# A change to a kernel

A Trainium2 kernel in Tile for eight cores. Each change is traced through the code before it is run; then its result is given, and at the end why.

## The inputs

From the reference program:

~~~python
kernel_name = 'mk_adaln_d1_jaxref_r4_a2eb44'
~~~

The reference program's inputs, by name, type and shape, before any split over the cores:

~~~text
L0_attn_x: bfloat16 [8, 1024, 256]
L0_attn_wq: bfloat16 [256, 256]
L0_attn_aq: bfloat16 [16, 256]
L0_attn_bq: bfloat16 [256, 16]
L0_attn_wk: bfloat16 [256, 256]
L0_attn_ak: bfloat16 [16, 256]
L0_attn_bk: bfloat16 [256, 16]
L0_attn_wv: bfloat16 [256, 256]
L0_attn_av: bfloat16 [16, 256]
L0_attn_bv: bfloat16 [256, 16]
L0_attn_wo: bfloat16 [256, 256]
L0_attn_ao: bfloat16 [16, 256]
L0_attn_bo: bfloat16 [256, 16]
L0_ffn_Wg: bfloat16 [4, 256]
L0_ffn_bg: bfloat16 [4]
L0_ffn_Wi: bfloat16 [1024, 256]
L0_ffn_Wo: bfloat16 [256, 1024]
L0_ffn_A: bfloat16 [4, 4, 256]
L0_ffn_B: bfloat16 [4, 1024, 4]
L0_c: bfloat16 [8, 256]
L0_wmod: bfloat16 [256, 1536]
~~~

## The kernel

This version passes the check below.

~~~python
import concourse.bass as bass
from concourse import mybir
BF = mybir.dt.bfloat16
F32 = mybir.dt.float32
ALU = mybir.AluOpType
AF = mybir.ActivationFunctionType
AX = mybir.AxisListType
PSUM = bass.MemoryType.PSUM
CW = 256
ORDER = (1, 2, 0, 3)
FIN = [(2, 3), (4, 5), (0, 1), (6,), (7,)]
SHIFT = 24.0
HIGH = 100.0
LOW = 46.0
LAG = 2
SLACK = 0.6
def input_shard_spec():
    b = ("core_a", "core_b", "hbm")
    return {"L0_attn_x": (b, None, None), "L0_c": (b, None)}
def kernel(tc, ins, outs):
    nc = tc.nc
    out = outs[0]
    x = ins["L0_attn_x"]
    ctxs = []
    def pool(*a, **k):
        p = tc.tile_pool(*a, **k)
        ctxs.append(p)
        return p.__enter__()
    cst = pool(name="cst", bufs=1)
    big = pool(name="big", bufs=1)
    wk_ = pool(name="work", bufs=3)
    pp = pool(name="pp", bufs=16)
    ps_c = pool(name="ps_c", bufs=1, space=PSUM)
    ps_a = pool(name="ps_a", bufs=7, space=PSUM)
    pe_cols = [0]
    def width(o):
        n = 1
        for d in o.shape[1:]:
            n *= d
        return n
    now = [0.0]
    free = {}
    step_end = [0.0]
    RATE = {"dve": (0.07, 1.0e-3), "pool": (0.15, 2.5e-3), "act": (0.06, 0.85e-3)}
    class Eng:
        def __init__(self, eng, key):
            self.eng, self.key = eng, key
        def __getattr__(self, name):
            f = getattr(self.eng, name)
            def call(*a, **k):
                o = a[0] if a else k["out"]
                n = width(a[1]) if name in ("tensor_reduce", "bn_stats") else width(o)
                b, r = RATE[self.key]
                if n <= 64:
                    b = max(b, 0.17)
                i = a[1] if len(a) > 1 else k.get("in_")
                if self.key == "dve" and name in ("tensor_copy", "tensor_scalar") and o.dtype == BF and i.dtype == BF:
                    r *= 0.55
                free[self.key] = max(free.get(self.key, 0.0), now[0]) + b + r * n
                step_end[0] = max(step_end[0], free[self.key])
                return f(*a, **k)
            return call
    VE, GE, AE = Eng(nc.vector, "dve"), Eng(nc.gpsimd, "pool"), Eng(nc.scalar, "act")
    def mm(o, **k):
        pe_cols[0] += width(o)
        return nc.tensor.matmul(o, **k)
    def tr(o, i, idn):
        pe_cols[0] += width(o)
        return nc.tensor.transpose(o, i, idn)
    xs = big.tile([128, 8, 256], BF, name="xs")
    def ldx(a, b):
        nc.sync.dma_start(out=xs[:, a:b, :], in_=x[:, a * 128:b * 128].rearrange("o (t p) d -> p (o t) d", p=128))
    c2 = cst.tile([2, 128], BF, name="c2")
    wmod = big.tile([128, 2, 1536], BF, name="wmod")
    wsrc = ins["L0_wmod"].rearrange("(k p) n -> p k n", p=128)
    wraw = {n: big.tile([128, 2, 256], BF, name="w" + n) for n in "qkvo"}
    Aall = cst.tile([128, 256], BF, name="Aall")
    Ball = cst.tile([128, 2, 4, 32], BF, name="Ball")
    warm = cst.tile([1, 8], F32, name="warm")
    ones = cst.tile([128, 512], BF, name="ones")
    ident = cst.tile([128, 128], BF, name="ident")
    zer = cst.tile([128, 240], BF, name="zer")
    VE.memset(zer[:], 0.0)
    VE.memset(Ball[:], 0.0)
    VE.memset(warm[:], 0.0)
    VE.memset(ones[:], 1.0)
    VE.memset(Aall[:], 0.0)
    nc.gpsimd.affine_select(out=ident[:], in_=ones[:, 0:128], compare_op=ALU.is_equal, fill=0.0, base=0,
                            pattern=[[-1, 128]], channel_multiplier=1)
    def lda(n, eng):
        i = "qkvo".index(n)
        eng.dma_start(out=Aall[32 * i:32 * i + 16, :], in_=ins["L0_attn_a" + n][:, :])
    def ldb(n, eng):
        i = "qkvo".index(n)
        eng.dma_start(out=Ball[:, :, i, 0:16], in_=ins["L0_attn_b" + n].rearrange("(t p) r -> p t r", p=128))
    def ldw(n):
        nc.sync.dma_start(out=wraw[n][:], in_=ins["L0_attn_w" + n].rearrange("(t p) d -> p t d", p=128))
    ldx(2, 4)
    nc.sync.dma_start(out=c2[:], in_=ins["L0_c"].rearrange("o (k p) -> (o k) p", k=2))
    ldb("q", nc.scalar)
    ldb("k", nc.scalar)
    AE.activation(warm[:], warm[:], AF.Exp)
    ldb("v", nc.scalar)
    ldb("o", nc.scalar)
    nc.sync.dma_start(out=wmod[:, :, 0:512], in_=wsrc[:, :, 0:512])
    ldw("q")
    lda("q", nc.sync)
    ldw("k")
    lda("k", nc.sync)
    ldx(0, 2)
    ldw("v")
    lda("v", nc.sync)
    ldx(4, 8)
    lda("o", nc.sync)
    ldw("o")
    nc.sync.dma_start(out=wmod[:, :, 512:1536], in_=wsrc[:, :, 512:1536])
    WiS = big.tile([128, 8, 256], BF, name="WiS")
    nc.sync.dma_start(out=WiS[:], in_=ins["L0_ffn_Wi"].rearrange("(p j) d -> p j d", j=8))
    WoS = big.tile([128, 2, 1024], BF, name="WoS")
    nc.sync.dma_start(out=WoS[:], in_=ins["L0_ffn_Wo"].rearrange("(t p) f -> p t f", p=128))
    GA = cst.tile([128, 256], BF, name="GA")
    nc.gpsimd.memset(GA[:], 0.0)
    nc.sync.dma_start(out=GA[0:4, :], in_=ins["L0_ffn_Wg"][:, :])
    nc.sync.dma_start(out=GA[4:20, :], in_=ins["L0_ffn_A"].rearrange("e r d -> (e r) d"))
    Bf = cst.tile([128, 4, 8, 4], BF, name="Bf")
    nc.sync.dma_start(out=Bf[:], in_=ins["L0_ffn_B"].rearrange("e (p j) r -> p e j r", j=8))
    bgb = cst.tile([128, 4], BF, name="bgb")
    nc.sync.dma_start(out=bgb[:], in_=ins["L0_ffn_bg"][:].partition_broadcast(128))
    pj = cst.tile([128, 4], F32, name="pj")
    pmask = cst.tile([128, 2], F32, name="pmask")
    nc.gpsimd.memset(pj[:], 1.0)
    nc.gpsimd.affine_select(out=pj[:], in_=pj[:], pattern=[[-32, 4]], compare_op=ALU.is_ge, fill=0.0, base=0,
                            channel_multiplier=1)
    nc.gpsimd.affine_select(out=pj[:], in_=pj[:], pattern=[[32, 4]], compare_op=ALU.is_ge, fill=0.0, base=15,
                            channel_multiplier=-1)
    VE.tensor_reduce(pmask[:, 0:1], pj[:], AX.X, ALU.add)
    VE.tensor_scalar(pmask[:, 1:2], pmask[:, 0:1], -1.0, 1.0, ALU.mult, ALU.add)
    inj = cst.tile([128, 2], F32, name="inj")
    ij = cst.tile([128, 2, 4], F32, name="ij")
    nc.gpsimd.memset(ij[:], 1.0)
    nc.gpsimd.affine_select(out=ij[:], in_=ij[:], pattern=[[16, 2], [-32, 4]], compare_op=ALU.is_equal, fill=0.0, base=-16,
                            channel_multiplier=1)
    VE.tensor_reduce(inj[:], ij[:], AX.X, ALU.add)
    injq = cst.tile([128, 2], F32, name="injq")
    VE.tensor_scalar(injq[:], inj[:], -4.0 * SHIFT, None, ALU.mult)
    notinj = cst.tile([128, 2], F32, name="notinj")
    VE.tensor_scalar(notinj[:], inj[:], -1.0, 1.0, ALU.mult, ALU.add)
    bo = cst.tile([128, 2, 16], BF, name="bo")
    nc.gpsimd.memset(bo[:], 1.0)
    nc.gpsimd.affine_select(out=bo[:], in_=bo[:], pattern=[[128, 2], [-16, 16]], compare_op=ALU.is_ge, fill=0.0, base=0,
                            channel_multiplier=1)
    nc.gpsimd.affine_select(out=bo[:], in_=bo[:], pattern=[[-128, 2], [16, 16]], compare_op=ALU.is_ge, fill=0.0, base=15,
                            channel_multiplier=-1)
    neg = cst.tile([128, 128], BF, name="neg")
    nc.gpsimd.memset(neg[:], -1e30)
    nc.gpsimd.affine_select(out=neg[:], in_=neg[:], pattern=[[1, 128]], compare_op=ALU.is_ge, fill=0.0, base=-1,
                            channel_multiplier=-1)
    negT = cst.tile([128, 128], BF, name="negT")
    nc.gpsimd.memset(negT[:], -1e30)
    nc.gpsimd.affine_select(out=negT[:], in_=negT[:], pattern=[[-1, 128]], compare_op=ALU.is_ge, fill=0.0, base=-1,
                            channel_multiplier=1)
    mn = cst.tile([128, 2, 2, 128], BF, name="mn")
    nc.gpsimd.memset(mn[:], 0.0)
    thr = cst.tile([128, 4, 4], F32, name="thr")
    VE.memset(thr[:], 1.2e-38)
    for e in range(1, 4):
        VE.memset(thr[:, e, 0:e], 0.0)
    mhalf = cst.tile([128, 2], F32, name="mhalf")
    VE.memset(mhalf[:], -0.5)
    Vc = [big.tile([128, 2, 16, 17], BF, name=f"V{c}") for c in range(4)]
    lo_t = [cst.tile([128, len(f), 128], BF, name=f"lo{i}") for i, f in enumerate(FIN)]
    Bp2 = [cst.tile([128, 8, 128], BF, name=f"Bp2{i}") for i in range(2)]
    sT = cst.tile([128, 2, 2], BF, name="sT")
    def mk_silu():
        th = cst.tile([2, 128], F32, name="th")
        AE.activation(th[:], c2[:], AF.Tanh, scale=0.5)
        sl = cst.tile([2, 128], F32, name="sl")
        VE.scalar_tensor_tensor(sl[:], th[:], 1.0, c2[:], ALU.add, ALU.mult)
        sl2 = cst.tile([2, 2, 128], BF, name="sl2")
        VE.tensor_scalar(sl2[:, 0, :], sl[:], 0.5, None, ALU.mult)
        VE.scalar_tensor_tensor(sl2[:, 1, :], sl[:], 0.5, sl2[:, 0, :], ALU.mult, ALU.subtract)
        sT_ps = ps_a.tile([128, 4], BF, name="sT_ps", tag="a")
        for hl in range(2):
            tr(sT_ps[:, 2 * hl:2 * hl + 2], sl2[:, hl, :], ident[0:2, 0:2])
        VE.tensor_copy(sT[:], sT_ps[:].rearrange("p (a b) -> p a b", a=2))
    modc = cst.tile([128, 8], F32, name="modc")
    def mod_cols(first, col0):
        ps = ps_a.tile([128, 4], F32, name="modps", tag="a")
        for jj in range(2):
            for dt in range(2):
                for k in range(2):
                    for hl in range(2):
                        mm(ps[:, 2 * jj + dt:2 * jj + dt + 1],
                                         lhsT=wmod[:, k, (first + jj) * 256 + dt * 128:(first + jj) * 256 + dt * 128 + 128],
                                         rhs=sT[:, hl, k:k + 1], start=(k + hl == 0), stop=(k + hl == 2))
        VE.tensor_copy(modc[:, col0:col0 + 2], ps[:, 0:2])
        VE.tensor_scalar(modc[:, col0 + 2:col0 + 4], ps[:, 2:4], 1.0, None, ALU.add)
    hT = big.tile([128, 2, 1024], BF, name="hT")
    h2T = big.tile([128, 2, 1024], BF, name="h2T")
    x2 = big.tile([128, 8, 256], F32, name="x2")
    def ln_stats(src, ts):
        n = len(ts)
        mv = wk_.tile([128, 2, 2], F32, name="mv", bufs=4)
        for i, t in enumerate(ts):
            st = wk_.tile([128, 6], F32, name="st", bufs=4)
            VE.bn_stats(st[:], src[:, t, :])
            VE.bn_aggr(mv[:, i, :], st[:])
        ve = wk_.tile([128, 2], F32, name="ve", bufs=4)
        GE.tensor_scalar(ve[:, 0:n], mv[:, 0:n, 1], 1.0, 1e-5, ALU.mult, ALU.add)
        rs = wk_.tile([128, 2], F32, name="rs", bufs=4)
        GE.tensor_tensor(rs[:, 0:n], ve[:, 0:n], mhalf[:, 0:n], ALU.pow)
        return mv, rs
    def ln_norm(src, ts, mv, rs):
        xn = wk_.tile([128, 2, 256], BF, name="xn", bufs=4)
        for i, t in enumerate(ts):
            VE.tensor_scalar(xn[:, i, :], src[:, t, :], mv[:, i, 0:1], rs[:, i:i + 1], ALU.subtract, ALU.mult)
        return xn
    def ln_tr(xn, ts, dst, mcol, act=False):
        n = len(ts)
        if act:
            pst = [ps_a.tile([128, 256], BF, name="lnps", tag="a") for _ in range(2)]
        else:
            ps = ps_a.tile([128, 2, 256], BF, name="lnps", tag="a")
            pst = [ps[:, dt] for dt in range(2)]
        for dt in range(2):
            for i in range(n):
                tr(pst[dt][:, i * 128:(i + 1) * 128], xn[:, i, dt * 128:(dt + 1) * 128], ident[:])
        for dt in range(2):
            sc, bi = modc[:, mcol + 2 + dt:mcol + 3 + dt], modc[:, mcol + dt:mcol + dt + 1]
            o = dst[:, dt, ts[0] * 128:(ts[-1] + 1) * 128]
            if act and dt == 1:
                AE.activation(o, pst[dt][:, 0:128 * n], AF.Identity, scale=sc, bias=bi)
            else:
                VE.tensor_scalar(o, pst[dt][:, 0:128 * n], sc, bi, ALU.mult, ALU.add)
    Bt = cst.tile([128, 256], BF, name="Bt")
    WT = {}
    def mk_bt(lo, hi):
        bt_ps = ps_a.tile([128, 256], BF, name="bt_ps", tag="a")
        for ot in range(2):
            tr(bt_ps[lo:hi, ot * 128:(ot + 1) * 128],
                                Ball[:, ot, lo // 32:hi // 32].rearrange("p a b -> p (a b)"), ident[:])
        AE.mul(Bt[lo:hi], bt_ps[lo:hi], 1.0 / 16.0)
    def mkw(n):
        i = "qkvo".index(n)
        ps = ps_a.tile([128, 2, 256], F32, name="wps", tag="a")
        for dt in range(2):
            for ot in range(2):
                mm(ps[:, dt, ot * 128:(ot + 1) * 128], lhsT=wraw[n][:, ot, dt * 128:(dt + 1) * 128],
                                 rhs=ident[:], start=(dt + ot == 0), stop=False)
        for dt in range(2):
            mm(ps[:, dt, :], lhsT=Aall[32 * i:32 * i + 16, dt * 128:(dt + 1) * 128],
                             rhs=Bt[32 * i:32 * i + 16, :], start=False, stop=(dt == 1))
        WT[n] = big.tile([128, 2, 256], BF, name="WT" + n)
        return ps
    kX01 = [big.tile([128, 2, 512], BF, name=f"kX01{i}") for i in range(2)]
    kXc = {c: [big.tile([128, 2, 256], BF, name=f"kX{c}{i}") for i in range(2)] for c in (2, 3)}
    qXc = [[big.tile([128, 2, 256], BF, name=f"qX{c}{i}") for i in range(2)] for c in range(4)]
    def kx(par, kb):
        if kb < 4:
            return kX01[par][:, :, kb * 128:(kb + 1) * 128]
        return kXc[kb // 2][par][:, :, (kb % 2) * 128:(kb % 2 + 1) * 128]
    def qx(par, t):
        return qXc[t // 2][par][:, :, (t % 2) * 128:(t % 2 + 1) * 128]
    def proj_mm(p, n, mt, cols):
        for k in range(2):
            mm(p, lhsT=WT[n][:, k, mt * 128:(mt + 1) * 128], rhs=hT[:, k, cols], start=(k == 0), stop=(k == 1))
    def proj_v(c, act=False):
        p = ps_a.tile([128, 2, 256], F32, name="vp", tag="a")
        for mt in range(2):
            for k in range(2):
                mm(p[:, mt, :], lhsT=hT[:, k, c * CW + mt * 128:c * CW + (mt + 1) * 128],
                   rhs=WT["v"][:, k, :], start=(k == 0), stop=(k == 1))
        o, i = Vc[c][:, :, :, 0:16], p[:].rearrange("p t (h d) -> p t h d", d=16)
        if act:
            AE.copy(o, i)
        else:
            VE.tensor_copy(o, i)
    def split(dst, src, ic, eng):
        for par in range(2):
            eng.tensor_scalar(dst[par][:], src[:], pmask[:, par:par + 1], ic[:, par:par + 1], ALU.mult, ALU.add)
    def proj_f(n, c, act=False):
        p = ps_a.tile([128, 2, 256], F32, name=n + "p", tag="a")
        for mt in range(2):
            proj_mm(p[:, mt, :], n, mt, slice(c * CW, (c + 1) * CW))
        f = wk_.tile([128, 2, 256], BF, name=n + "f", bufs=2)
        if act:
            g = wk_.tile([128, 2, 256], BF, name="s" + n, bufs=2)
            AE.copy(f[:], p[:])
            AE.activation(g[:], p[:], AF.Square)
            return f, g
        VE.tensor_copy(f[:], p[:])
        g = wk_.tile([128, 2, 256], BF, name="s" + n, bufs=2)
        GE.tensor_tensor(g[:], f[:], f[:], ALU.mult)
        return f, g
    def g_exact(t):
        mx = wk_.tile([128, 4, 4], F32, name="mx")
        for kb in [t] + list(range(t)):
            for jp in (0, 2):
                ps = [ps_a.tile([128, 4, 128], F32, name="Sn", tag="a") for _ in range(2)]
                if kb == t:
                    for p in ps:
                        mm(p[:], lhsT=ident[:], rhs=neg[:].unsqueeze(1).to_broadcast([128, 4, 128]), start=True, stop=False,
                           skip_group_check=True)
                for mt in range(2):
                    for par in range(2):
                        for j in (jp, jp + 1):
                            r = slice(32 * j, 32 * j + 32)
                            nc.tensor.matmul(ps[j - jp][:, 2 * mt + par, :], lhsT=qx(par, t)[r, mt, :],
                                             rhs=kx(par, kb)[r, mt, :], start=(kb != t), stop=True, skip_group_check=True)
                for j in (jp, jp + 1):
                    if kb == t:
                        VE.tensor_reduce(mx[:, j, :], ps[j - jp][:], AX.X, ALU.max)
                    else:
                        m2 = wk_.tile([128, 4], F32, name="m2")
                        VE.tensor_reduce(m2[:], ps[j - jp][:], AX.X, ALU.max)
                        VE.tensor_tensor(mx[:, j, :], mx[:, j, :], m2[:], ALU.max)
                yield
        set_nat(mx, 0.0)
        yield
        set_rows(t, ps_a.tile([128, 2, 2, 128], BF, name="mnT", tag="a"))
        yield
    def set_nat(mx, back):
        for par in range(2):
            o = mn[:, par].rearrange("p m (j r) -> p m j r", r=32)[:, :, :, 16 * (1 - par)]
            VE.tensor_scalar(o, mx[:].rearrange("p j (m r) -> p m j r", r=2)[:, :, :, par], back, -1.0,
                                    ALU.add, ALU.mult)
    def set_rows(t, ps):
        for par in range(2):
            for mt in range(2):
                tr(ps[:, par, mt, :], mn[:, par, mt, :], ident[:])
        for par in range(2):
            VE.scalar_tensor_tensor(qx(par, t), qx(par, t), notinj[:, par:par + 1], ps[:, par], ALU.mult, ALU.add)
    def exact_fallback(t, banks, trb):
        mx = wk_.tile([128, 4, 4], F32, name="mx")
        md = wk_.tile([128, 4, 4], F32, name="md")
        n = (t + 1) * 128
        for j in range(4):
            r = slice(32 * j, 32 * j + 32)
            for i in range(4):
                mt, par = divmod(i, 2)
                for b, k0 in enumerate(range(0, n, 512)):
                    ps, k1 = banks[b], min(n, k0 + 512)
                    for s0, tl in ((0, kX01), (512, kXc[2]), (768, kXc[3])):
                        a, e = max(k0, s0), min(k1, s0 + tl[0].shape[2])
                        if a < e:
                            nc.tensor.matmul(ps[:, a - k0:e - k0], lhsT=qx(par, t)[r, mt, :], rhs=tl[par][r, mt, a - s0:e - s0],
                                             start=True, stop=(e < n), skip_group_check=True)
                    if k1 == n:
                        VE.tensor_reduce(md[:, j, i:i + 1], ps[:, n - 128 - k0:n - k0], AX.X, ALU.max)
                        nc.tensor.matmul(ps[:, n - 128 - k0:n - k0], lhsT=ident[:], rhs=neg[:], start=False, stop=True,
                                         skip_group_check=True)
                    if b == 0:
                        VE.tensor_reduce(mx[:, j, i:i + 1], ps[:, 0:k1 - k0], AX.X, ALU.max)
                    else:
                        m2 = wk_.tile([128, 4], F32, name="m2")
                        VE.tensor_reduce(m2[:, 0:1], ps[:, 0:k1 - k0], AX.X, ALU.max)
                        VE.tensor_tensor(mx[:, j, i:i + 1], mx[:, j, i:i + 1], m2[:, 0:1], ALU.max)
        VE.tensor_scalar(md[:], md[:], 4.0 * 80.0, None, ALU.subtract)
        VE.tensor_tensor(md[:], md[:], mx[:], ALU.max)
        VE.scalar_tensor_tensor(mx[:], mx[:], 4.0 * 70.0, md[:], ALU.add, ALU.min)
        set_nat(mx, 4.0 * SHIFT)
        set_rows(t, trb)
    kmx = cst.tile([16, 1], F32, name="kmx")
    kbs = cst.tile([16, 1], F32, name="kbs")
    flg = {c: cst.tile([1, 1], mybir.dt.int32, name=f"flg{c}") for c in (1, 2, 3)}
    def flag(c, qm):
        kc = wk_.tile([16, 1], F32, name="kc")
        VE.scalar_tensor_tensor(kc[:], kmx[:], 1.0 / (16.0 * HIGH * HIGH), kbs[:], ALU.mult, ALU.max)
        vi = wk_.tile([16, 1], BF, name="vi")
        VE.tensor_scalar(vi[:], qm, kc[:], 1.0, ALU.mult, ALU.is_ge)
        return vi
    def flag_mm(c, vi):
        ps = ps_a.tile([1, 1], F32, name="vps", tag="a")
        mm(ps[:], lhsT=vi[:], rhs=ones[0:16, 0:1], start=True, stop=True)
        VE.tensor_copy(flg[c][:], ps[:])
    flag_reg = {}
    def guard(t):
        c = t // 2
        if c not in flag_reg:
            flag_reg[c] = nc.values_load(flg[c][0:1, 0:1], min_val=0, max_val=16)
        banks = [ps_a.tile([128, 512], F32, name="Sn", tag="a") for _ in range(1 if t < 4 else 2)]
        trb = ps_a.tile([128, 2, 2, 128], BF, name="mnT", tag="a")
        kept = dict(free), pe_cols[0]
        with tc.If(flag_reg[c] > 0):
            exact_fallback(t, banks, trb)
        free.update(kept[0])
        pe_cols[0] = kept[1]
    def g_proj(c):
        ts = (2 * c, 2 * c + 1)
        mv, rs = ln_stats(xs, ts)
        yield
        xn = ln_norm(xs, ts, mv, rs)
        yield
        ln_tr(xn, ts, hT, 0)
        yield
        act = c == 2
        kf, sk = proj_f("k", c, act)
        yield
        split(kXc[c], kf, inj, VE)
        qf, sq = proj_f("q", c, act)
        yield
        split(qXc[c], qf, injq, VE if c == 2 else GE)
        proj_v(c, act)
        yield
        ps = ps_a.tile([16, 2, 256], F32, name="nps", tag="a")
        for i, f in enumerate((sk, sq)):
            for mt in range(2):
                mm(ps[:, i, :], lhsT=bo[:, mt, :], rhs=f[:, mt, :], start=(mt == 0), stop=(mt == 1))
        nm = wk_.tile([16, 2], F32, name="nm")
        VE.tensor_reduce(nm[:], ps[:], AX.X, ALU.max)
        VE.tensor_tensor(kmx[:], kmx[:], nm[:, 0:1], ALU.max)
        vi = flag(c, nm[:, 1:2])
        yield
        yield
        flag_mm(c, vi)
        done.add(c)
        yield
    quads = []
    for c in ORDER:
        for t in (2 * c, 2 * c + 1):
            order = [t] + list(range(t))
            for n, kb in enumerate(order):
                quads.append((t, kb, n == 0, n == len(order) - 1))
    Sx, Px, cns, cxs = {}, {}, {}, [None]
    def q_scores(u):
        t, kb, first, last = quads[u]
        Sx[u] = [ps_a.tile([128, 2, 2, 128], F32, name="S", tag="a") for _ in range(4)]
        for jp in (0, 2):
            for mt in range(2):
                for par in range(2):
                    for j in (jp, jp + 1):
                        r = slice(32 * j, 32 * j + 32)
                        nc.tensor.matmul(Sx[u][j][:, mt, par, :], lhsT=kx(par, kb)[r, mt, :],
                                         rhs=qx(par, t)[r, mt, :], start=(kb != t or t > 1 or mt + par == 0), stop=(kb != t or t > 1),
                                         skip_group_check=True)
        if kb == t and t < 2:
            for j in range(4):
                mm(Sx[u][j][:].rearrange("p m r q -> p (m r) q"), lhsT=ident[:],
                   rhs=negT[:].unsqueeze(1).to_broadcast([128, 4, 128]), start=False, stop=True, skip_group_check=True)
    def q_exp(u):
        t, kb, first, last = quads[u]
        S = Sx.pop(u)
        Px[u] = []
        for j in range(4):
            P = pp.tile([128, 4, 128], BF, name="P")
            Px[u].append(P)
            AE.activation(P[:], S[j][:].rearrange("p m r q -> p (m r) q"), AF.Exp, scale=0.25)
            if kb == t and t > 1:
                nc.gpsimd.affine_select(out=P[:], in_=P[:], pattern=[[0, 4], [1, 128]],
                                        compare_op=ALU.is_ge, fill=0.0, base=0, channel_multiplier=-1)
                free["pool"] = max(free.get("pool", 0.0), now[0]) + 0.6
    def q_pv(u):
        t, kb, first, last = quads[u]
        Ps = Px.pop(u)
        if first:
            cxs[0] = ps_c.tile([128, 512], F32, name="cx")
        cx = cxs[0][:, 0:272].rearrange("p (j m r e) -> p j m r e", j=4, m=2, r=2)
        for j in range(4):
            for m in range(2):
                for par in range(2):
                    i = 2 * m + par
                    nc.tensor.matmul(cx[:, j, m, par, :], lhsT=Ps[j][:, i, :], rhs=Vc[kb // 2][:, kb % 2, 8 * m + 2 * j + par, :],
                                     start=(first and j + i == 0), stop=(last and j + i == 6), skip_group_check=True)
        if last:
            rc = wk_.tile([128, 4, 2, 2], F32, name="rc")
            VE.reciprocal(rc[:], cx[:, :, :, :, 16])
            cn = cns[t] = wk_.tile([128, 2, 4, 2, 16], BF, name="cn", bufs=8)
            for m in range(2):
                VE.tensor_tensor(cn[:, m], cx[:, :, m, :, 0:16],
                                        rc[:, :, m].unsqueeze(3).to_broadcast([128, 4, 2, 16]), ALU.mult)
            for i, f in enumerate(FIN):
                if f[-1] == t:
                    add(g_finish(i), 10 + i if i < len(FIN) - 1 else 9)
    gsb = cst.tile([128, 2, 256], F32, name="gsb")
    WiT = big.tile([128, 2, 8, 128], BF, name="WiT")
    WoT = big.tile([128, 8, 256], BF, name="WoT")
    GAT = cst.tile([128, 2, 20], BF, name="GAT")
    BT = [big.tile([128, 8, 128], BF, name=f"BT{i}") for i in range(2)]
    flock = []
    half = [0]
    done = set()
    srep = cst.tile([128, 2, 2, 128], BF, name="srep")
    graw = cst.tile([128, 512], F32, name="graw")
    gm = cst.tile([128, 512], F32, name="gm")
    sg = cst.tile([128, 512], F32, name="sg")
    def gate_mm():
        for i, j in enumerate((2, 5)):
            gp = ps_a.tile([128, 256], F32, name="gp", tag="a")
            for k in range(2):
                for hl in range(2):
                    mm(gp[:], lhsT=srep[:, hl, k, :], rhs=wmod[:, k, j * 256:(j + 1) * 256],
                       start=(k + hl == 0), stop=(k + hl == 2))
            AE.copy(graw[:, i * 256:(i + 1) * 256], gp[:])
    def gates():
        ga_ = gsb[:].rearrange("p a b -> p (a b)")
        GE.tensor_scalar(gm[:], graw[:], 0.25, None, ALU.max)
        GE.tensor_scalar(sg[:], graw[:], 0.0, None, ALU.is_ge)
        yield
        GE.tensor_scalar(ga_, graw[:], -0.25, None, ALU.min)
        GE.tensor_tensor(gm[:], gm[:], ga_, ALU.subtract)
        yield
        GE.tensor_tensor(gm[:], gm[:], sg[:], ALU.mult)
        GE.tensor_tensor(ga_, ga_, gm[:], ALU.add)
        yield
    def g_prep():
        mod_cols(3, 4)
        yield from gates()
        while free["pool"] > now[0] + 3:
            yield
        ps = mkw("o")
        VE.tensor_tensor(WT["o"][:], ps[:], gsb[:, 0:1, :].to_broadcast([128, 2, 256]), ALU.mult)
        done.add("out")
        yield
        for k in range(2):
            ps = ps_a.tile([128, 8, 128], BF, name="wips", tag="a")
            for j in range(8):
                tr(ps[:, j, :], WiS[:, j, k * 128:(k + 1) * 128], ident[:])
            AE.copy(WiT[:, k], ps[:])
            yield
        ps = ps_a.tile([128, 2, 128], BF, name="gaps", tag="a")
        for k in range(2):
            tr(ps[:, k, :], GA[:, k * 128:(k + 1) * 128], ident[:])
        VE.tensor_copy(GAT[:], ps[:, :, 0:20])
        Bs = Bf[:].rearrange("p e j r -> p j e r")
        v4 = lambda i, o0: Bp2[i][:, :, o0:o0 + 16].rearrange("p j (e r) -> p j e r", r=4)
        GE.tensor_copy(v4(0, 0), Bs)
        GE.tensor_copy(v4(1, 16), Bs)
        GE.tensor_scalar(v4(1, 0), Bs, -1.0, None, ALU.mult)
        yield
        for jh in range(2):
            ps = ps_a.tile([128, 4, 256], BF, name="wops", tag="a")
            for j in range(4):
                for t in range(2):
                    src = WoS[:, t, :].rearrange("p (q j) -> p j q", j=8)[:, jh * 4 + j, :]
                    tr(ps[:, j, t * 128:(t + 1) * 128], src, ident[:])
            VE.tensor_tensor(WoT[:, jh * 4:(jh + 1) * 4, :], ps[:], gsb[:, 1:2, :].to_broadcast([128, 4, 256]), ALU.mult)
            yield
        for i in range(2):
            ps = ps_a.tile([128, 8, 128], BF, name="btps", tag="a")
            for j in range(8):
                tr(ps[:, j, :], Bp2[i][:, j, :], ident[:])
            VE.tensor_copy(BT[i][:], ps[:])
            yield
        done.add("ffn")
    every = [big.tile([128, 8, 256 * len(f)], BF, name=f"ev{i}") for i, f in enumerate(FIN)]
    obs = [big.tile([128, len(f), 256], BF, name=f"ob{i}") for i, f in enumerate(FIN)]
    def dummy(n, w=512):
        d = ps_a.tile([128, 512], F32, name="warmup", tag="a")
        for _ in range(n):
            mm(d[:, 0:w], lhsT=ones[:, 0:128], rhs=ones[:, 0:w], start=True, stop=True)
    def g_finish(fi):
        ts = FIN[fi]
        n = len(ts)
        W = 128 * n
        tsl = slice(ts[0], ts[-1] + 1)
        hs = slice(ts[0] * 128, (ts[-1] + 1) * 128)
        tail = fi == len(FIN) - 1
        yield
        if not tail:
            yield
        while "out" not in done:
            yield
        cT = wk_.tile([128, 2, 256], BF, name="cT")
        ps2 = ps_a.tile([128, 2, 2, 128], BF, name="cps2", tag="a")
        for i, t in enumerate(ts):
            for k in range(2):
                tr(ps2[:, k, i, :], cns[t][:, k].rearrange("p j r d -> p (j r d)"), ident[:])
        VE.tensor_copy(cT[:, :, 0:W], ps2[:, :, 0:n].rearrange("p k t q -> p k (t q)"))
        if tail and len(gens) == 1:
            dummy(2)
        yield
        op = ps_a.tile([128, 2, 256], F32, name="op", tag="a")
        for i in range(n):
            for k in range(2):
                mm(op[:, i, :], lhsT=cT[:, k, i * 128:(i + 1) * 128], rhs=WT["o"][:, k, :],
                                 start=(k == 0), stop=(k == 1))
        VE.tensor_tensor(x2[:, tsl, :], op[:, 0:n], xs[:, tsl, :], ALU.add)
        if tail:
            dummy(8 if len(gens) == 1 else 4)
        yield
        mv, rs = ln_stats(x2, ts)
        yield
        if not tail:
            yield
        xn = ln_norm(x2, ts, mv, rs)
        yield
        ln_tr(xn, ts, h2T, 4, act=tail)
        yield
        if tail:
            while len(gens) > 1:
                yield
        while "ffn" not in done:
            yield
        rp = ps_a.tile([128, 2, 20], F32, name="rp", tag="a")
        for i, t in enumerate(ts):
            for k in range(2):
                mm(rp[:, i, :], lhsT=h2T[:, k, t * 128:(t + 1) * 128], rhs=GAT[:, k, :],
                                 start=(k == 0), stop=(k == 1))
        nf = 512 // W
        def f_base(ps, b):
            for f in range(nf):
                for k in range(2):
                    mm(ps[:, f, :], lhsT=WiT[:, k, nf * b + f, :], rhs=h2T[:, k, hs],
                                     start=(f + k == 0), stop=False)
        def f_lora(ps, b, s, last=True):
            for f in range(nf):
                mm(ps[:, f, :], lhsT=BT[s][:, nf * b + f, :], rhs=lT[:, 0:W], start=False,
                                 stop=(last and f == nf - 1), skip_group_check=(s == 1 and not tail))
        if tail:
            St = [[ps_a.tile([128, nf, W], F32, name="Sf", tag="a") for _ in range(2)] for _ in range(2)]
            f_base(St[0][0], 0)
            f_base(St[0][1], 1)
            f_base(St[1][0], 0)
        sh = [128, n, 4]
        R = wk_.tile([128, 2, 20], F32, name="R", bufs=3)
        L = wk_.tile([128, 2, 4], F32, name="L")
        VE.tensor_tensor(L[:, 0:n], rp[:, 0:n, 0:4], bgb[:].unsqueeze(1).to_broadcast(sh), ALU.add)
        VE.tensor_copy(R[:, 0:n, 4:20], rp[:, 0:n, 4:20])
        Ln = L[:, 0:n]
        D = wk_.tile([128, 2, 4, 4], F32, name="D")
        VE.tensor_tensor(D[:, 0:n], Ln.unsqueeze(2).to_broadcast([128, n, 4, 4]),
                                Ln.unsqueeze(3).to_broadcast([128, n, 4, 4]), ALU.subtract)
        m1 = wk_.tile([128, 2], F32, name="m1")
        VE.tensor_reduce(m1[:, 0:n], Ln, AX.X, ALU.max)
        VE.tensor_tensor(D[:, 0:n], D[:, 0:n], thr[:].unsqueeze(1).to_broadcast([128, n, 4, 4]), ALU.is_ge)
        d = wk_.tile([128, 2, 4], F32, name="d")
        VE.tensor_tensor(d[:, 0:n], Ln, m1[:, 0:n].unsqueeze(2).to_broadcast(sh), ALU.subtract)
        rank = wk_.tile([128, 2, 4], F32, name="rank")
        VE.tensor_reduce(rank[:, 0:n], D[:, 0:n], AX.X, ALU.add)
        ex = wk_.tile([128, 2, 2, 4], F32, name="ex")
        if tail:
            AE.activation(ex[:, 0, 0:n], d[:, 0:n], AF.Exp)
        lo = lo_t[fi]
        rk4 = rank[:, 0:n].unsqueeze(3).to_broadcast([128, n, 4, 4])
        low = R[:, 0:n, 4:20].rearrange("p t (e r) -> p t e r", r=4)
        for s in range(2):
            VE.scalar_tensor_tensor(lo[:, :, 16 * s:16 * s + 16].rearrange("p t (e r) -> p t e r", r=4), rk4, float(s),
                                           low, ALU.is_equal, ALU.mult)
        yield
        if not tail:
            yield
            AE.activation(ex[:, 0, 0:n], d[:, 0:n], AF.Exp)
        lps = ps_a.tile([128, 2, 128], BF, name="lps", tag="a")
        for i in range(n):
            tr(lps[:, i, :], lo[:, i, :], ident[:])
        if tail:
            f_base(St[1][1], 1)
        lT = wk_.tile([128, 256], BF, name="lT")
        VE.tensor_copy(lT[:, 0:W], lps[:, 0:n].rearrange("p t q -> p (t q)"))
        VE.scalar_tensor_tensor(ex[:, 1, 0:n], rank[:, 0:n], 1.0, ex[:, 0, 0:n], ALU.is_equal, ALU.mult)
        zr = wk_.tile([128, 2, 2], F32, name="zr", bufs=3)
        VE.tensor_reduce(zr[:, :, 0:n], ex[:, :, 0:n], AX.X, ALU.add)
        w = wk_.tile([128, 2, 2], F32, name="w", bufs=3)
        VE.reciprocal(w[:, 0, 0:n], zr[:, 0, 0:n])
        if tail:
            VE.tensor_tensor(w[:, 1, 0:n], w[:, 0, 0:n], zr[:, 1, 0:n], ALU.mult)
        else:
            rrep = wk_.tile([128, 2, 128], BF, name="rrep")
            for i in range(n):
                VE.tensor_scalar(rrep[:, i, :], ones[:, 0:128], zr[:, 1, i:i + 1], None, ALU.mult)
            yield
            rb_ps = ps_a.tile([128, 256], F32, name="rb_ps", tag="a")
            for i in range(n):
                mm(rb_ps[:, i * 128:(i + 1) * 128], lhsT=rrep[:, i, :], rhs=ident[:], start=True, stop=True)
            rb = wk_.tile([128, 256], BF, name="rb")
            VE.tensor_copy(rb[:, 0:W], rb_ps[:, 0:W])
            rbb = rb[:, 0:W].unsqueeze(1).to_broadcast([128, nf, W])
        rr = [wk_.tile([128, 8, W], BF, name=f"rr{s}{n}", bufs=(3 - s if n == 2 else 2)) for s in range(2)]
        if not tail:
            yield
            while len(flock) > 1:
                yield
            flock.append(fi)
            pss = {}
            for b in range(8 // nf + 1):
                if b < 8 // nf:
                    pss[b] = ps_a.tile([128, nf, W], F32, name="fps", tag="a")
                    f_base(pss[b], b)
                    f_lora(pss[b], b, 0)
                    VE.tensor_scalar(rr[0][:, nf * b:nf * b + nf, :], pss[b][:], 0.0, None, ALU.max)
                if b:
                    ps, js = pss.pop(b - 1), slice(nf * (b - 1), nf * b)
                    f_lora(ps, b - 1, 1)
                    VE.scalar_tensor_tensor(rr[1][:, js, :], ps[:], 0.0, rbb, ALU.max, ALU.mult)
                    if n == 2:
                        GE.tensor_tensor(rr[0][:, js, :], rr[0][:, js, :], rr[1][:, js, :], ALU.add)
                yield
            if n == 2:
                yield
            po = ps_a.tile([128, 2, 256], F32, name="po", tag="a")
            for i in range(n):
                js = [(0, j) for j in range(8)] if n == 2 else [(s, j) for s in range(2) for j in range(8)]
                for k, (s, j) in enumerate(js):
                    mm(po[:, i, :], lhsT=rr[s][:, j, i * 128:(i + 1) * 128], rhs=WoT[:, j, :],
                                     start=(k == 0), stop=(k == len(js) - 1))
                    if k % 4 == 3 and (n == 2 or k == 7):
                        yield
            for i in range(n):
                VE.scalar_tensor_tensor(obs[fi][:, i, :], po[:, i, :], w[:, 0, i:i + 1], x2[:, ts[i], :], ALU.mult, ALU.add)
            flock.pop()
        else:
            for s in range(2):
                for b in range(2):
                    for s_ in range(s + 1):
                        f_lora(St[s][b], b, s_, s_ == s)
                    o = rr[s][:, nf * b:nf * b + nf, :]
                    if b == 0:
                        AE.activation(o, St[s][b][:], AF.Relu)
                    else:
                        VE.tensor_scalar(o, St[s][b][:], 0.0, None, ALU.max)
            for i in range(n):
                pos = []
                for s in range(2):
                    po = ps_a.tile([128, 256], F32, name="po", tag="a")
                    pos.append(po)
                    for j in range(8):
                        mm(po[:], lhsT=rr[s][:, j, i * 128:(i + 1) * 128], rhs=WoT[:, j, :],
                                         start=(j == 0), stop=(j == 7))
                tm = wk_.tile([128, 256], F32, name="tm", bufs=1)
                VE.scalar_tensor_tensor(tm[:], pos[0][:], w[:, 0, i:i + 1], x2[:, ts[i], :], ALU.mult, ALU.add)
                VE.scalar_tensor_tensor(obs[fi][:, i, :], pos[1][:], w[:, 1, i:i + 1], tm[:], ALU.mult, ALU.add)
        cc.remote_dma_broadcast_einops(every[fi][:], obs[fi][:].rearrange("p t d -> p (t d)"), remote_sem=cc.sems[fi],
                                       repeat="R p f -> S p R f")
    E = mybir.EngineType
    with tc.collective(replica_groups=[list(range(8))], shared_outs=[e[:] for e in every], sems=len(FIN)) as cc:
        with tc.manual_schedule(engines={E.PE, E.Activation, E.DVE, E.Pool}):
            gens = []
            def add(g, pr):
                gens.append([pr, now[0], g])
                gens.sort(key=lambda e: e[0])
            def step(e):
                step_end[0] = now[0]
                try:
                    next(e[2])
                    e[1] = step_end[0] + 0.15
                except StopIteration:
                    gens.remove(e)
            def phase(budget=1e9):
                c0 = pe_cols[0]
                fin = [e for e in gens if e[0] >= 10][3:]
                for e in list(gens):
                    if e not in fin and e[1] <= now[0] + SLACK and pe_cols[0] - c0 < budget:
                        step(e)
            def cover(us):
                n = min(int(us * 2), 8)
                if n:
                    dummy(n)
            def drain(g):
                for e in list(gens):
                    if e[2] is g:
                        while e in gens:
                            if e[1] > now[0]:
                                cover(e[1] - now[0])
                                now[0] = e[1]
                            step(e)
            def g_zero():
                for t in (0, 1):
                    yield from g_exact(t)
            pjg = {2: g_proj(2), 0: g_zero(), 3: g_proj(3)}
            t0, t1 = (2, 3), (0, 1)
            dummy(9)
            st0 = ln_stats(xs, t0)
            mk_silu()
            mk_bt(0, 64)
            xn0 = ln_norm(xs, t0, *st0)
            mod_cols(0, 0)
            for c in range(4):
                nc.gpsimd.memset(Vc[c][:, :, :, 16:17], 1.0)
            GE.tensor_copy(srep[:], sT[:].unsqueeze(3).to_broadcast([128, 2, 2, 128]))
            dummy(2)
            psq = mkw("q")
            AE.copy(WT["q"][:], psq[:])
            st1 = ln_stats(xs, t1)
            for i in range(2):
                nc.gpsimd.memset(Bp2[i][:], 0.0)
            for i in range(len(FIN)):
                nc.gpsimd.memset(lo_t[i][:], 0.0)
            psk = mkw("k")
            VE.tensor_copy(WT["k"][:], psk[:])
            dummy(2)
            xn1 = ln_norm(xs, t1, *st1)
            pst = [ps_a.tile([128, 512], BF, name="lnps", tag="a") for _ in range(2)]
            for ts, xn in ((t0, xn0), (t1, xn1)):
                for dt in range(2):
                    for i, t in enumerate(ts):
                        tr(pst[dt][:, t * 128:(t + 1) * 128], xn[:, i, dt * 128:(dt + 1) * 128], ident[:])
            VE.tensor_scalar(hT[:, 0, 0:512], pst[0][:], modc[:, 2:3], modc[:, 0:1], ALU.mult, ALU.add)
            AE.activation(hT[:, 1, 0:512], pst[1][:], AF.Identity, scale=modc[:, 3:4], bias=modc[:, 1:2])
            mk_bt(64, 128)
            hs_ps = ps_a.tile([128, 2], F32, name="hs_ps", tag="a")
            for dt in range(2):
                for i in range(2):
                    mm(hs_ps[:, dt:dt + 1], lhsT=xn1[:, i, dt * 128:(dt + 1) * 128], rhs=ones[:, 0:1], start=(i == 0), stop=(i == 1))
            dummy(2)
            kp = [ps_a.tile([128, 512], F32, name="kp", tag="a") for _ in range(2)]
            for mt in range(2):
                proj_mm(kp[mt][:], "k", mt, slice(0, 512))
            qb = [ps_a.tile([128, 512], F32, name="qp", tag="a") for _ in range(2)]
            for mt in range(2):
                proj_mm(qb[mt][:], "q", mt, slice(0, 512))
            qp = [b[:, 256:512] for b in qb]
            sk0 = cst.tile([128, 2, 512], BF, name="sk0")
            sq0 = cst.tile([128, 2, 256], BF, name="sq0")
            hb = cst.tile([128, 2], F32, name="hb")
            VE.scalar_tensor_tensor(hb[:], hs_ps[:], 1.0 / 256.0, modc[:, 2:4], ALU.mult, ALU.mult)
            hbb = cst.tile([128, 2], BF, name="hbb")
            VE.tensor_tensor(hbb[:], hb[:], modc[:, 0:2], ALU.add)
            for par in range(2):
                VE.tensor_scalar(kX01[par][:, 0, :], kp[0][:], pmask[:, par:par + 1], inj[:, par:par + 1], ALU.mult, ALU.add)
            for d, s_, mt in ((sk0, kp, 1), (sq0, qp, 1), (sk0, kp, 0), (sq0, qp, 0)):
                AE.activation(d[:, mt, :], s_[mt] if s_ is qp else s_[mt][:], AF.Square)
            kb_ps = ps_a.tile([128, 2], F32, name="kb_ps", tag="a")
            for mt in range(2):
                for k in range(2):
                    mm(kb_ps[:, mt:mt + 1], lhsT=WT["k"][:, k, mt * 128:(mt + 1) * 128], rhs=hbb[:, k:k + 1],
                       start=(k == 0), stop=(k == 1))
            skb = cst.tile([128, 2], BF, name="skb")
            AE.activation(skb[:], kb_ps[:], AF.Square)
            dummy(4)
            nps = ps_a.tile([16, 512], F32, name="nps", tag="a")
            for mt in (1, 0):
                mm(nps[:], lhsT=bo[:, mt, :], rhs=sk0[:, mt, :], start=(mt == 1), stop=(mt == 0))
            npq = ps_a.tile([16, 257], F32, name="npq", tag="a")
            for mt in (1, 0):
                mm(npq[:, 0:256], lhsT=bo[:, mt, :], rhs=sq0[:, mt, :], start=(mt == 1), stop=(mt == 0))
            for mt in range(2):
                mm(npq[:, 256:257], lhsT=bo[:, mt, :], rhs=skb[:, mt:mt + 1], start=(mt == 0), stop=(mt == 1))
            for par in range(2):
                AE.activation(kX01[par][:, 1, :], kp[1][:], AF.Identity, scale=pmask[:, par:par + 1], bias=inj[:, par:par + 1])
            VE.tensor_reduce(kmx[:], nps[:], AX.X, ALU.max)
            qm = cst.tile([16, 1], F32, name="qm")
            VE.tensor_reduce(qm[:], npq[:, 0:256], AX.X, ALU.max)
            VE.tensor_scalar(kbs[:], npq[:, 256:257], 1.0 / (16.0 * LOW * LOW), None, ALU.mult)
            vi = flag(1, qm[:])
            VE.tensor_scalar(qXc[1][0][:, 0, :], qp[0], pmask[:, 0:1], injq[:, 0:1], ALU.mult, ALU.add)
            for par in range(2):
                AE.activation(qXc[1][par][:, 1, :], qp[1], AF.Identity, scale=pmask[:, par:par + 1], bias=injq[:, par:par + 1])
            dummy(5)
            flag_mm(1, vi)
            VE.tensor_scalar(qXc[1][1][:, 0, :], qp[0], pmask[:, 1:2], injq[:, 1:2], ALU.mult, ALU.add)
            add(pjg[0], 4)
            add(pjg[2], 0)
            P2, Z0 = gens
            step(P2)
            for par in range(2):
                VE.tensor_scalar(qXc[0][par][:, 0, :], qb[0][:, 0:256], pmask[:, par:par + 1], None, ALU.mult)
            psv = mkw("v")
            AE.copy(WT["v"][:], psv[:])
            guard(2)
            guard(3)
            q_scores(0)
            for par in range(2):
                AE.activation(qXc[0][par][:, 1, :], qb[1][:, 0:256], AF.Copy, scale=pmask[:, par:par + 1])
            q_exp(0)
            step(P2)
            proj_v(1)
            step(P2)
            gate_mm()
            q_scores(1)
            q_exp(1)
            step(P2)
            step(P2)
            proj_v(0)
            q_scores(2)
            free.update(dve=1.0, pool=3.0, act=0.0)
            for e in gens:
                e[1] = 1.0
            add(g_prep(), 2)
            first_q = {c: min(i for i, q in enumerate(quads) if q[0] // 2 == c) for c in ORDER}
            PAD = 1900
            for u in range(2, len(quads) + LAG):
                t_start, c_start = now[0], pe_cols[0]
                free["act"] = max(free["act"], now[0])
                if u < len(quads):
                    q_exp(u)
                    phase(1200)
                for c in ORDER[1:]:
                    if u + (1 if c == 0 else 3) == first_q[c]:
                        drain(pjg[c])
                        if c == 2:
                            add(pjg[3], 5)
                    if u + 2 == first_q[c] and c != 0:
                        guard(2 * c)
                        guard(2 * c + 1)
                if u + 1 < len(quads):
                    q_scores(u + 1)
                q_pv(u - LAG)
                now[0] += 0.95
                half[0] = 1
                phase(1200)
                half[0] = 0
                while u < len(quads) and pe_cols[0] - c_start < PAD and not quads[u - LAG][3]:
                    mm(cxs[0][:, 272:512], lhsT=ones[:, 0:128], rhs=zer[:], start=False, stop=False, skip_group_check=True)
                now[0] = max(now[0] + 0.95, free["act"] - 0.5, t_start + 1.2 + (pe_cols[0] - c_start) / 2200.0)
            while gens:
                phase()
                now[0] += 0.5
        for i, f in enumerate(FIN):
            cc.wait_inc(cc.sems[i], 16, acquire=[every[i][:]])
            for k, t in enumerate(f):
                nc.sync.dma_start(out=out[:, t * 128:(t + 1) * 128, :].rearrange("r p d -> p r d"),
                                  in_=every[i][:, :, k * 256:(k + 1) * 256])
    for p in reversed(ctxs):
        p.__exit__(None, None, None)
~~~

## The check

Each version is built for the chip and then run in the instruction-level simulator with its race detector on. The run must end, and the outputs must be finite and agree with the reference within bounds. A version can fail by a data race, a semaphore race, a deadlock, NaN or inf, wrong values, a read of memory that it has not written, or a refusal by the build. The simulator fills memory that was never written with NaN and refuses most reads of bytes that still belong to an earlier tile. Tile gives a tile its slot at its first write; tiles of one tag take their slots in the order in which the code first writes them, while other ready work may be reordered; a deadlock over slots is found when the kernel is built.

## Change 1, to the kernel above

~~~diff
--- before.py
+++ after.py
@@ -524,8 +524,8 @@
         Bs = Bf[:].rearrange("p e j r -> p j e r")
         v4 = lambda i, o0: Bp2[i][:, :, o0:o0 + 16].rearrange("p j (e r) -> p j e r", r=4)
         GE.tensor_copy(v4(0, 0), Bs)
-        GE.tensor_copy(v4(1, 16), Bs)
-        GE.tensor_scalar(v4(1, 0), Bs, -1.0, None, ALU.mult)
+        GE.tensor_copy(v4(1, 48), Bs)
+        GE.tensor_scalar(v4(1, 32), Bs, -1.0, None, ALU.mult)
         yield
         for jh in range(2):
             ps = ps_a.tile([128, 4, 256], BF, name="wops", tag="a")
@@ -602,10 +602,13 @@
                 for k in range(2):
                     mm(ps[:, f, :], lhsT=WiT[:, k, nf * b + f, :], rhs=h2T[:, k, hs],
                                      start=(f + k == 0), stop=False)
-        def f_lora(ps, b, s, last=True):
+        def f_lora(*todo):
             for f in range(nf):
-                mm(ps[:, f, :], lhsT=BT[s][:, nf * b + f, :], rhs=lT[:, 0:W], start=False,
-                                 stop=(last and f == nf - 1), skip_group_check=(s == 1 and not tail))
+                for ps, b, s, last in todo:
+                    r = slice(32 * s, 32 * s + 32)
+                    pe_cols[0] += W // len(todo)
+                    nc.tensor.matmul(ps[:, f, :], lhsT=BT[s][r, nf * b + f, :], rhs=lT[r, 0:W], start=False,
+                                     stop=(last and f == nf - 1), skip_group_check=(s == 1 and not tail))
         if tail:
             St = [[ps_a.tile([128, nf, W], F32, name="Sf", tag="a") for _ in range(2)] for _ in range(2)]
             f_base(St[0][0], 0)
@@ -633,8 +636,8 @@
         lo = lo_t[fi]
         rk4 = rank[:, 0:n].unsqueeze(3).to_broadcast([128, n, 4, 4])
         low = R[:, 0:n, 4:20].rearrange("p t (e r) -> p t e r", r=4)
-        for s in range(2):
-            VE.scalar_tensor_tensor(lo[:, :, 16 * s:16 * s + 16].rearrange("p t (e r) -> p t e r", r=4), rk4, float(s),
+        for s, c0 in ((0, 0), (0, 32), (1, 48)):
+            VE.scalar_tensor_tensor(lo[:, :, c0:c0 + 16].rearrange("p t (e r) -> p t e r", r=4), rk4, float(s),
                                            low, ALU.is_equal, ALU.mult)
         yield
         if not tail:
@@ -673,14 +676,18 @@
             flock.append(fi)
             pss = {}
             for b in range(8 // nf + 1):
+                todo = []
                 if b < 8 // nf:
                     pss[b] = ps_a.tile([128, nf, W], F32, name="fps", tag="a")
                     f_base(pss[b], b)
-                    f_lora(pss[b], b, 0)
+                    todo.append((pss[b], b, 0, True))
+                if b:
+                    todo.append((pss[b - 1], b - 1, 1, True))
+                f_lora(*todo)
+                if b < 8 // nf:
                     VE.tensor_scalar(rr[0][:, nf * b:nf * b + nf, :], pss[b][:], 0.0, None, ALU.max)
                 if b:
                     ps, js = pss.pop(b - 1), slice(nf * (b - 1), nf * b)
-                    f_lora(ps, b - 1, 1)
                     VE.scalar_tensor_tensor(rr[1][:, js, :], ps[:], 0.0, rbb, ALU.max, ALU.mult)
                     if n == 2:
                         GE.tensor_tensor(rr[0][:, js, :], rr[0][:, js, :], rr[1][:, js, :], ALU.add)
@@ -699,15 +706,18 @@
                 VE.scalar_tensor_tensor(obs[fi][:, i, :], po[:, i, :], w[:, 0, i:i + 1], x2[:, ts[i], :], ALU.mult, ALU.add)
             flock.pop()
         else:
-            for s in range(2):
-                for b in range(2):
-                    for s_ in range(s + 1):
-                        f_lora(St[s][b], b, s_, s_ == s)
-                    o = rr[s][:, nf * b:nf * b + nf, :]
-                    if b == 0:
-                        AE.activation(o, St[s][b][:], AF.Relu)
-                    else:
-                        VE.tensor_scalar(o, St[s][b][:], 0.0, None, ALU.max)
+            for s, b in ((0, 0), (0, 1), (1, 0), (1, 1)):
+                if (s, b) == (0, 0):
+                    f_lora((St[0][0], 0, 0, True))
+                elif (s, b) == (0, 1):
+                    f_lora((St[0][1], 1, 0, True))
+                    f_lora((St[1][0], 0, 0, False), (St[1][1], 1, 1, False))
+                    f_lora((St[1][1], 1, 0, True), (St[1][0], 0, 1, True))
+                o = rr[s][:, nf * b:nf * b + nf, :]
+                if b == 0:
+                    AE.activation(o, St[s][b][:], AF.Relu)
+                else:
+                    VE.tensor_scalar(o, St[s][b][:], 0.0, None, ALU.max)
             for i in range(n):
                 pos = []
                 for s in range(2):
@@ -841,14 +851,14 @@
             add(pjg[0], 4)
             add(pjg[2], 0)
             P2, Z0 = gens
-            step(P2)
-            for par in range(2):
-                VE.tensor_scalar(qXc[0][par][:, 0, :], qb[0][:, 0:256], pmask[:, par:par + 1], None, ALU.mult)
             psv = mkw("v")
             AE.copy(WT["v"][:], psv[:])
             guard(2)
             guard(3)
             q_scores(0)
+            step(P2)
+            for par in range(2):
+                VE.tensor_scalar(qXc[0][par][:, 0, :], qb[0][:, 0:256], pmask[:, par:par + 1], None, ALU.mult)
             for par in range(2):
                 AE.activation(qXc[0][par][:, 1, :], qb[1][:, 0:256], AF.Copy, scale=pmask[:, par:par + 1])
             q_exp(0)
~~~

### Trace

1. The diff, hunk by hunk.
- `g_prep`: the second LoRA block in `Bp2[1]` moves from columns 0:32 to 32:64.
- `f_lora`: takes `(ps, b, s, last)` tuples, slices `BT[s]` and `lT` to partitions 32s:32s+32, and interleaves the tuples for each `f`.
- `lo`: writes columns 0:16 and 32:48 (s=0) and 48:64 (s=1).
- Non-tail loop: one `f_lora(*todo)` covers `pss[b]` with s=0 and `pss[b-1]` with s=1.
- Tail: the four `St` banks get a new order and pairing.
- Startup: `step(P2)` and the `qXc[0]` mt=0 copies move behind `mkw("v")`, the guards and `q_scores(0)`.

2. Algebra of the new layout. `Bp2[0]` holds B in 0:16, `Bp2[1]` holds -B in 32:48 and B in 48:64. After `tr(ps[:, j, :], Bp2[i][:, j, :], ident[:])` these columns are partitions of `BT`. With s=0, rows 0:32 give B·lo0, since rows 16:32 are zero on both sides. With s=1, rows 32:64 give -B·lo0 + B·lo1. The old full contraction gave the same two terms. For `St[1][*]` or `pss` the sum is base + B·lo0, then -B·lo0 + B·lo1, as before. The values close.

3. Are the zero rows written? `nc.gpsimd.memset(Bp2[i][:], 0.0)` and `nc.gpsimd.memset(lo_t[i][:], 0.0)` cover whole tiles before their users. `lT` is copied from all 128 partitions of `lps` for columns 0:W. Rows 16:32 are therefore zero, not NaN. Closed.

4. Operand legality. Both operands start at partition 0 or 32, with K=32, and the output is 128 partitions from 0. These starts are legal row-tile positions. The score matmuls use the same slicing by `r`. Closed.

5. Non-tail, n=2: W=256, nf=2, b runs 0..4.
- b=0: `f_base(pss[0])`, then s=0 for f=0,1, then the relu read by VectorE.
- b=1: `f_base(pss[1])`, then (pss1, s0, f0), (pss0, s1, f0), (pss1, s0, f1), (pss0, s1, f1).
- b=4: only (pss3, s1), so `todo` is never empty.

Does s=1 overtake the relu of its bank? The relu on `pss[b-1]` was recorded in the previous trip, so Tile orders the later write after it. Do two row tiles meet in one bank? Inside one call row tile 0 writes `pss[b]` and row tile 1 writes `pss[b-1]`, two PSUM tiles. Between (pss0, s0) and (pss0, s1) stand the full-height `f_base(pss[1])` matmuls and the relu dependency. Closed. For n=1, nf=4, b runs 0..2 with the same pattern.

6. PSUM slots in the non-tail loop. `pss[b]` was already allocated while `pss[b-1]` was held, and still is. No tile lives across an extra yield. Closed.

7. Accumulation state in the tail. W=128 and nf=4, so each `St` tile is one 2 KiB bank. `f_base` puts `start` only on f+k==0, and later columns find cleared bits. All LoRA matmuls use `start=False`, after every `f_base`: `f_base(St[1][1], 1)` precedes the `lT` copy. Stops: St[1][0] gets (s0, False) then (s1, True); St[1][1] gets (s1, False) then (s0, True). One stop ends each group. The addition order alone changes. Closed.

8. Tail issue order against row tiles, with bank names 10 and 11 for `St[1][0]` and `St[1][1]`. The call `f_lora((St[1][0], 0, 0, False), (St[1][1], 1, 1, False))` ends with
- (10, f=3, rows 0:32)
- (11, f=3, rows 32:64).

The call `f_lora((St[1][1], 1, 0, True), (St[1][0], 0, 1, True))` begins with
- (11, f=0, rows 0:32)
- (10, f=0, rows 32:64).

The second and third are neighbours on TensorE, both write bank 11 across all four quadrants, and they sit on different row tiles. What separates them? No VectorE or ScalarE instruction reads bank 11 until the relu after both calls, and no full-height matmul stands between. Only queue order is left.

9. Is queue order enough? The Trainium skill's PSUM page says different row tiles may not access the same bank at the same time, that software must ensure this, and that such writes raise `PSUM_COLLISION` at four or more fp32 columns. Here each writes 128 columns. The skill's TensorE page says matmuls on distinct row groups run concurrently, starting about 4 ns apart, while completing in program order. Row tile 0 is free once (10, f=3) has streamed, slightly before (11, f=3) on row tile 1 has finished. So (11, f=0) can start while (11, f=3) still writes bank 11. Different columns of the bank do not help. Tile itself adds only queue order between two TensorE instructions.

10. Does the same occur elsewhere in the tail? (10, f=3, row tile 0) and (10, f=0, row tile 1) are three apart; row tile 1 must first finish (11, f=3), which was issued after (10, f=3), and matmuls complete in order. That pair is kept apart. The fault sits at the swap of the two calls. The score matmuls do not show it: `Sx[u][j]` gives each row slice `r` its own tile.

11. Startup move. `qb[0]` now stays live through `mkw("v")`, the guards and `q_scores(0)`. Does the seven-slot tag `a` block? When the four S tiles are written, `qb[0]` and `qb[1]` are the holders whose readers come later: 2 + 4 = 6. `psv`, the guards' `banks` and `trb`, and `vps` are released by instructions earlier in program order. No cycle follows. The next new tile is `proj_v(1)`, after both `qb` readers and `q_exp(0)`.

12. Are moved writes read too early? `guard(2)`, `guard(3)` and `q_scores(0)` have t=2 or 3 and so use `qXc[1]`, not `qXc[0]`. The ScalarE half of `qXc[0]` already followed `q_scores(0)`. `step(P2)` first runs `ln_stats(xs, (4, 5))`, which needs no PSUM and nothing from the guards. The number of P2 steps is unchanged. Closed.

13. Weighing. Values, slots, zero fill, group flags and the startup move hold. What remains is step 8: two row tiles writing bank 11 back to back with nothing between, present in this PE order on every run. Whether the check reports it depends on the detector modelling concurrent row tiles; if it relied on TensorE queue order alone, the version would pass. The forecast is a PSUM bank conflict in the last tile's FFN.

Verdict before the run: it fails with a data race (chance of passing: 42 in 100).

### Result

The version failed with a data race.

~~~text
concourse.bass_interp.WorkerRaceCondition: Worker process crashed during simulation: 2 (exit code 1), 3 (exit code 1), 4 (exit code 1), 5 (exit code 1), 6 (exit code 1), 7 (exit code 1)
Worker 2 raised bass_rust.PsumBankConflict: PSUM bank conflict (core 1): PE WRITE(Sf_3944) and the earlier PE WRITE(Sf_3944) both use PSUM bank 4, partitions 0-31, and nothing orders them: the earlier instruction is PE instruction #3632 and engine PE is only synchronized with PE instructions through #3584. PSUM collision: two Tensor Engine matmuls from different row tiles (stationary operands at SBUF partitions 32 and 0, tiling mode 32x128) write the same PSUM bank quadrant (partitions 0-127 and 0-127) without ordering. The PE array runs different row tiles of one tiling mode concurrently; on  [cut]
Prior Instruction I-4023 :  PE Matmult out=[dt.float32@Sf_3944_set+384:[[512, 128], [1, 128]]] in=[dt.bfloat16@lT_3997_set+8192:[[256, 32], [1, 128]], dt.bfloat16@BT1_238_set+33664:[[1024, 32], [1, 128]]] start_tensor_calc=False stop_tensor_calc=False tile_size=(32, 128) tile_position=(32, 0) ldweights=False  layer=timed_kernel
Current Instruction I-4024 :  PE Matmult out=[dt.float32@Sf_3944_set:[[512, 128], [1, 128]]] in=[dt.bfloat16@lT_3997_set:[[256, 32], [1, 128]], dt.bfloat16@BT0_237_set+512:[[1024, 32], [1, 128]]] start_tensor_calc=False stop_tensor_calc=False tile_size=(32, 128) tile_position=(0, 0) ldweights=False  layer=timed_kernel
Prior Instruction Traceback:
File "kernel.py", line 906, in kernel
phase()
File "kernel.py", line 753, in phase
step(e)
File "kernel.py", line 744, in step
next(e[2])
File "kernel.py", line 714, in g_finish
f_lora((St[1][0], 0, 0, False), (St[1][1], 1, 1, False))
File 
~~~

## Trying a fix

Steps 8 and 9 found this fault. `Sf_3944` is `St[1][1]`: the prior write at +384 is f=3 from partition 32, the current one f=0 from partition 0. The message's rest is cut. The repair must keep differing row tiles from writing either `St[1]` bank without an intervening wait, including `St[1][0]`.

~~~diff
--- before.py
+++ after.py
@@ -525,4 +525,5 @@
         v4 = lambda i, o0: Bp2[i][:, :, o0:o0 + 16].rearrange("p j (e r) -> p j e r", r=4)
         GE.tensor_copy(v4(0, 0), Bs)
+        nc.gpsimd.tensor_copy(v4(1, 0), Bs)
         GE.tensor_copy(v4(1, 48), Bs)
         GE.tensor_scalar(v4(1, 32), Bs, -1.0, None, ALU.mult)
@@ -606,5 +607,5 @@
             for f in range(nf):
                 for ps, b, s, last in todo:
-                    r = slice(32 * s, 32 * s + 32)
+                    r = slice(0, 128) if tail and s else slice(32 * s, 32 * s + 32)
                     pe_cols[0] += W // len(todo)
                     nc.tensor.matmul(ps[:, f, :], lhsT=BT[s][r, nf * b + f, :], rhs=lT[r, 0:W], start=False,
@@ -708,10 +709,5 @@
         else:
             for s, b in ((0, 0), (0, 1), (1, 0), (1, 1)):
-                if (s, b) == (0, 0):
-                    f_lora((St[0][0], 0, 0, True))
-                elif (s, b) == (0, 1):
-                    f_lora((St[0][1], 1, 0, True))
-                    f_lora((St[1][0], 0, 0, False), (St[1][1], 1, 1, False))
-                    f_lora((St[1][1], 1, 0, True), (St[1][0], 0, 1, True))
+                f_lora((St[s][b], b, s, True))
                 o = rr[s][:, nf * b:nf * b + nf, :]
                 if b == 0:
~~~

Each tail bank now gets one LoRA matmul per column block. For s=1 a full-height contraction gives B·lo0 - B·lo0 + B·lo1, with all other rows zero, so no second row tile enters either bank. The loop still uses rows 32:64 and its pairing. The added Pool copy bypasses the schedule proxy, so generator order stays as it was. The remaining risk is a second fault behind the first, perhaps in the output exchange; it weighs little. Chance of passing: 90 in 100.

The patched version passed the check.

The run confirms that the patched version passes, with the row-tile pairing in the non-tail loop intact; it was not run on a chip. The patch cures the fault in both `St[1]` banks. It gives up the tail's pairing of two row tiles: the s=1 matmuls there contract over all 128 partitions again, and B·lo0 is still added and cancelled. No other printed place needs mending.

## Why change 1 failed

The rule comes from the message and the Trainium skill's PSUM page: different row tiles must not write one bank quadrant at the same time, and software must prevent it. Before the change `f_lora` contracted over all 128 partitions, so no LoRA matmul of the tail sat on a small row tile. A chip would likely be harmed too: that page measured error 1004 for such writes at four or more fp32 columns, and these have 128; this pair was not run there.

The trace in hindsight. The forecast was right. Step 8 decided it by following the writes across the boundary between the two calls, and step 9 supplied the rule and the 128 columns against the threshold of four.

Step 11 holds: "released by instructions earlier in program order" covers `psv`, the guards' tiles and `vps`. `AE.copy(WT["v"][:], psv[:])`, the `tc.If` blocks and `flag_mm(1, vi)` all precede `q_scores(0)`. Recounted, 2 + 4 = 6 of seven slots stands.

Step 10 claims too much with "That pair is kept apart". (10, f=3, row tile 0) and (10, f=0, row tile 1) are consecutive writes of one bank from different row tiles, and only TensorE's own order lies between them. The message counts PE as synchronized only through #3584, and (10, f=3) was issued just before #3632, so the check's rule does not clear that pair either. The run stopped at the bank 11 pair, so the bank 10 pair was not reported; the patched version removes both.

The open doubt of step 13, whether the detector models concurrent row tiles, is settled: it does.

To carry over. When matmuls are split into row tiles, list the writes to each PSUM bank, across call boundaries too, and look for a wait, such as another engine's dependency brings, or an explicit drain between writes from different row tiles; queue order alone does not separate them. In the loop kept here, the VectorE relu stands between every such pair, so no run shown rests on a full-height matmul alone.
